# A change to a kernel

A Trainium2 kernel in raw Bass. Each change is traced through the code before it is run; then its result is given, and at the end why.

## The inputs

From the reference program:

~~~python
kernel_name = 'mk_flamingo_gated_d4_seqx_r4_1de105'
~~~

The reference program's inputs, by name, type and shape:

~~~text
x: float32 [16, 128, 256]
ctx_1024: float32 [16, 128, 256]
mask_Bx1xSxS2_ff1: float32 [16, 1, 128, 128]
g_xattn: float32 [4]
g_ffn: float32 [4]
L0_ffn_w_q: float32 [256, 512]
L0_ffn_w_k: float32 [256, 512]
L0_ffn_w_gate: float32 [256, 64]
L0_ffn_value_experts: float32 [8, 8, 256, 64]
L0_ffn_output_experts: float32 [8, 8, 64, 256]
L1_ffn_weight_q: int8 [256, 256]
L1_ffn_weight_scale: float32 [256]
L1_ffn_bias: float32 [256]
L2_xattn_Wq: float32 [256, 256]
L2_xattn_bq: float32 [256]
L2_xattn_Wk: float32 [256, 256]
L2_xattn_bk: float32 [256]
L2_xattn_Wv: float32 [256, 256]
L2_xattn_bv: float32 [256]
L2_xattn_Wp: float32 [256, 256]
L2_xattn_bp: float32 [256]
L2_xattn_r_w_bias: float32 [1, 1, 16, 16]
L2_xattn_r_r_bias: float32 [1, 1, 16, 16]
L2_xattn_Wo: float32 [256, 256]
L2_xattn_bo: float32 [256]
L2_ffn_U1: float32 [256, 64]
L2_ffn_V1: float32 [64, 1024]
L2_ffn_b1: float32 [1024]
L2_ffn_U2: float32 [1024, 64]
L2_ffn_V2: float32 [64, 256]
L2_ffn_b2: float32 [256]
L3_xattn_Wq: float32 [256, 256]
L3_xattn_bq: float32 [256]
L3_xattn_Wk: float32 [256, 256]
L3_xattn_bk: float32 [256]
L3_xattn_Wv: float32 [256, 256]
L3_xattn_bv: float32 [256]
L3_xattn_Wo: float32 [256, 256]
L3_xattn_bo: float32 [256]
L3_ffn_router: float32 [256, 8]
L3_ffn_experts_gate: float32 [8, 256, 128]
L3_ffn_experts_up: float32 [8, 256, 128]
L3_ffn_experts_down: float32 [8, 128, 256]
L3_ffn_shared_gate: float32 [256, 256]
L3_ffn_shared_up: float32 [256, 256]
L3_ffn_shared_down: float32 [256, 256]
~~~

## The kernel

This version passes the check below. Parts that the changes do not touch are left out, as marked.

~~~python
from contextlib import ExitStack
import math
import numpy as np
import concourse.bass as bass
from concourse import mybir
ALU = mybir.AluOpType
ACT = mybir.ActivationFunctionType
AX = mybir.AxisListType
F32 = mybir.dt.float32
F32R = mybir.dt.float32r
BF16 = mybir.dt.bfloat16
I32 = mybir.dt.int32
I8 = mybir.dt.int8
B = 16
# ... lines 15 to 42 left out
    return [2 * bank, 2 * bank + 1, 2 * bank + 8, 2 * bank + 9]
def pair_masks():
    odd = (np.arange(128) // HD) % 2
    return np.stack([1 - odd, odd], axis=1).astype(np.float32)
PRIME = 16
def after(n):
    return n + PRIME
def loads(n, parity, transfers=1):
    return after(n * (8 * transfers) + (16 - 8 * parity) * transfers)
def stores(n, parity):
    return after(n * 8 + (-8 * parity))
def split_product(pe, out, x_parts, w_parts, first, last):
    (x_hi, x_lo), (w_hi, w_lo) = x_parts, w_parts
    pe.matmul(out, x_hi, w_hi, start=first, stop=False)
    pe.matmul(out, x_hi, w_lo, start=False, stop=False)
    return pe.matmul(out, x_lo, w_hi, start=False, stop=last)
def in_three_phases(engine, step):
    step(-1, 1, middle=False, tail=False)
    step(0, 0, tail=False)
# ... lines 62 to 67 stand in the diff
    step(B, 0, ahead=False, front=False, middle=False)
def in_four_phases(engine, step, chunk=lambda b, expert, kind: None):
    step(-1, 1, middle=False, tail=False, end=False)
    step(0, 0, tail=False, end=False)
    chunk(0, 0, 0)
    step(1, 1, end=False)
    chunk(1, 0, 1)
    with engine.Fori(0, (B - 6) // 2) as i:
        step(i * 2 + 2, 0)
        chunk(i * 2 + 2, i + 1, 0)
        step(i * 2 + 3, 1)
        chunk(i * 2 + 3, i + 1, 1)
    step(B - 4, 0)
    chunk(B - 4, B // 2 - 2, 0)
    step(B - 3, 1)
    chunk(B - 3, B // 2 - 2, 1)
    step(B - 2, 0, ahead=False)
    chunk(B - 2, B // 2 - 1, 0)
    step(B - 1, 1, ahead=False, front=False)
    chunk(B - 1, B // 2 - 1, 1)
    step(B, 0, ahead=False, front=False, middle=False)
    step(B + 1, 1, ahead=False, front=False, middle=False, tail=False)
def in_two_phases(engine, step):
    step(-1, 1, main=False)
    with engine.Fori(0, (B - 2) // 2) as i:
# ... lines 93 to 122 left out
class LayerNorm:
    def __init__(self, k, ctx, name):
# ... lines 125 to 127 left out
        sem = lambda n: k.semaphore(ctx, f"{name}_{n}")
# ... lines 129 to 132 left out
        self.rstd_ready, self.xn_ready = sem("rstd"), sem("xn")
# ... lines 134 to 144 left out
    def normalize(self, dve, b, x):
        dve.wait_ge(self.rstd_ready, after(b + 1))
        return dve.tensor_scalar(self.xn[:, :], x, self.mv[:, 0:1], self.rstd[:, :],
                                 ALU.subtract, ALU.mult).then_inc(self.xn_ready, 1)
def stage_retention(k, x_in, x_out, next_weights):
    nc = k.nc
    with ExitStack() as ctx:
        sb = lambda n, s, t=F32: ctx.enter_context(nc.sbuf_tensor("ret_" + n, s, t))
        ps = lambda n, s, t=F32: ctx.enter_context(nc.psum_tensor("ret_" + n, s, t))
        sem = lambda n: k.semaphore(ctx, "ret_" + n)
# ... lines 155 to 161 left out
        ln = LayerNorm(k, ctx, "ret_ln")
# ... lines 163 to 187 left out
        with nc.Block() as block:
            @block.sync
            def _(sp):
                def load_x(n, v):
                    sp.dma_start(x[v][:, :], x_in[n]).then_inc(x_loaded[v], 16)
# ... lines 193 to 199 left out
                def step(b, u, ahead=True, front=True, middle=True, tail=True, end=True):
                    nu = 1 - u
                    if ahead and (not isinstance(b, int) or b + 3 < B):
                        sp.wait_ge(xs_r, after(b + 2))
                        load_x(b + 3, nu)
                        sp.wait_ge(kT_r, after(b + 2))
                        load_transposed(b + 3, nu)
                    if end:
                        sp.wait_ge(xo_r, after(b - 1))
                        sp.dma_start(x_out[b - 2], xo[u][:, :]).then_inc(out_s[u], 16)
                        if not isinstance(b, int) or b < B:
                            load_residual(b, u)
                    if tail and (not isinstance(b, int) or b + 1 < B):
                        sp.wait_ge(pair_r, after(b))
                        load_context(b + 1, nu)
                load_x(0, 0)
                load_x(1, 1)
# ... lines 217 to 229 left out
                def step(b, u, ahead=True, front=True, middle=True, tail=True, end=True):
                    nu = 1 - u
                    if ahead:
                        ln.inverse_root(pool, b + 2)
                    if front:
                        pool.wait_ge(cT_loaded[nu], loads(b + 1, nu))
                        pool.wait_ge(kT_r, after(b + 1))
                        pool.tensor_tensor(k_parts[:, :, :, :], cT[nu][:, :, :, :],
                                           k_rot[:, :, :, :].to_broadcast([128, 2, DT, S]), ALU.mult).then_inc(kp_r, 1)
                        pool.wait_ge(kp_r, after(b + 2))
                        pool.wait_ge(scps_r, after(b * 4))
                        pool.tensor_tensor(kT[nu][:, :, :], k_parts[:, 0], k_parts[:, 1], ALU.add).then_inc(kT_r, 1)
# ... lines 242 to 250 left out
            def _(dve):
                def step(b, u, ahead=True, front=True, middle=True, tail=True, end=True):
# ... lines 253 to 262 left out
                    if middle:
                        if isinstance(b, int) and b == 0:
# ... lines 265 to 293 left out
            def _(act):
                def step(b, u, ahead=True, front=True, middle=True, tail=True, end=True):
                    if front:
                        act.wait_ge(qT_r, after(b + 2))
                        act.wait_ge(scps_r, after(b * 4 + 4))
                        for par in range(2):
                            last = act.activation(qz[:, :, par, :], qT[:, :, :], ACT.Copy, scale=k.pair_mask[:, par:par + 1])
                        last.then_inc(qz_r, 1)
                    if tail:
                        act.wait_ge(pair_r, after(b))
                        act.wait_ge(oT_r, after(b - 1))
                        act.activation(o_even[:, :, :], pair_out[:, :, 0, :], ACT.Copy, scale=k.pair_mask[:, 0:1]).then_inc(even_r, 1)
# ... lines 306 to 308 left out
                def chunk(b, e, kind):
                    if not isinstance(b, int) or b + 2 < B:
                        act.wait_ge(chunk_lo, after(b + 1))
                        next_weights.load_chunk(act, staging, e + 1, kind, staged)
                    if not isinstance(b, int) or b + 1 < B:
# ... lines 314 to 365 left out
class SwitchWeights:
# ... lines 367 to 376 left out
    def load(self, engine):
        for tile, name in ((self.wg, "w_gate"), (self.wq, "w_q"), (self.wk, "w_k")):
            engine.dma_start(tile[:, :, :], self.ins["L0_ffn_" + name].rearrange("(t p) n -> p t n", p=128)).then_inc(self.loaded, 16)
        engine.dma_start(self.causal[:, :], self.ins["c_causal"]).then_inc(self.loaded, 16)
        engine.dma_start(self.rank[:, :, :], self.ins["c_rank"]).then_inc(self.loaded, 16)
    def load_chunk(self, engine, staging, e, kind, loaded):
        if kind == 0:
            engine.dma_start(staging[0][:, :, :], self.ins["w_value"][:, bass.ds(e, 1), :].rearrange(
                "(t p) a n -> p t (a n)", p=128)).then_inc(loaded[0], 16)
        else:
            engine.dma_start(staging[1][:, :, :], self.ins["w_out"][:, bass.ds(e, 1), :, :].rearrange(
# ... lines 388 to 390 left out
def stage_switch_attention(k, x_in, x_out, weights, chosen):
    nc = k.nc
    TOP = 17.33
    with ExitStack() as ctx:
        sb = lambda n, s, t=F32: ctx.enter_context(nc.sbuf_tensor("moa_" + n, s, t))
        ps = lambda n, s, t=F32: ctx.enter_context(nc.psum_tensor("moa_" + n, s, t))
        sem = lambda n: k.semaphore(ctx, "moa_" + n)
# ... lines 398 to 403 left out
        ln = LayerNorm(k, ctx, "moa_ln")
# ... lines 405 to 443 left out
        with nc.Block() as block:
            @block.sync
            def _(sp):
# ... lines 447 to 463 left out
                with sp.Fori(0, B // 2 - 1) as i:
# ... lines 465 to 477 left out
            def _(pool):
# ... lines 479 to 482 left out
                with pool.Fori(0, B) as b:
# ... lines 484 to 622 left out
            def _(pe):
# ... lines 624 to 629 left out
                def step(b, u, front=True, main=True):
# ... lines 631 to 644 left out
                    if front:
                        pe.wait_ge(ln.xn_ready, after(b + 2))
# ... lines 647 to 679 left out
                    elif main:
# ... lines 681 to 702 left out
def stage_distances(k, x_in, dist, later_weights):
    nc = k.nc
    TINY = 1.0e-30
    with ExitStack() as ctx:
        sb = lambda n, s, t=F32: ctx.enter_context(nc.sbuf_tensor("dist_" + n, s, t))
        ps = lambda n, s, t=F32: ctx.enter_context(nc.psum_tensor("dist_" + n, s, t))
        sem = lambda n: k.semaphore(ctx, "dist_" + n)
# ... lines 710 to 712 left out
        ln = LayerNorm(k, ctx, "dist_ln")
# ... lines 714 to 723 left out
        with nc.Block() as block:
            @block.sync
            def _(sp):
                def load_x(n, v):
                    sp.dma_start(x[v][:, :], x_in[n]).then_inc(x_loaded[v], 16)
# ... lines 729 to 731 left out
                def step(b, u, ahead=True, front=True, middle=True, tail=True):
                    nu = 1 - u
                    if ahead and (not isinstance(b, int) or b + 3 < B):
                        sp.wait_ge(ln.xn_ready, after(b + 2))
                        load_x(b + 3, nu)
                        sp.wait_ge(products, after(b + 2))
                        load_context(b + 3, nu)
                    if tail:
                        sp.wait_ge(d_ready, after(b))
                        sp.dma_start(dist[b - 1], d[nu][:, :]).then_inc(d_stored[nu], 16)
                for n in range(2):
                    load_x(n, n)
                    load_context(n, n)
                in_three_phases(sp, step)
# ... lines 746 to 748 left out
            def _(pool):
                k.prime(pool)
                pool.memset(ones[:, :], 1.0).then_inc(ones_set, 1)
                with pool.Fori(0, B) as b:
                    ln.inverse_root(pool, b)
            @block.vector
            def _(dve):
# ... lines 756 to 792 left out
                in_three_phases(dve, step)
            @block.scalar
            def _(act):
                later_weights.load(act)
                def step(b, u, ahead=True, front=True, middle=True, tail=True):
                    nu = 1 - u
                    if front:
                        act.wait_ge(c_loaded[nu], loads(b + 1, nu, 2))
                        act.wait_ge(square, after(b * 3))
                        act.wait_ge(aa_ready, after(b + 1))
                        act.activation(csq[:, :], c[nu][:, :], ACT.Square, accum_out=aa[:, nu:nu + 1]).then_inc(aa_ready, 1)
                        act.wait_ge(products, after(b + 1))
                        act.wait_ge(xT_ps, after(b + 2))
                        act.activation(yT[:, :, :], t_ps[:, 0:D].rearrange("p (t s) -> p t s", s=S), ACT.Copy)
                        act.activation(y2T[:, :, :], t_ps[:, 0:D].rearrange("p (t s) -> p t s", s=S), ACT.Square).then_inc(yT_ready, 1)
                    if middle:
                        act.wait_ge(square, after(b * 3 + 3))
                        act.wait_ge(d_ready, after(b))
                        act.activation(root[:, :], d2[:, :], ACT.Sqrt).then_inc(root_ready, 1)
                in_three_phases(act, step)
            @block.tensor
            def _(pe):
                def step(b, u, ahead=True, front=True, middle=True, tail=True):
                    nu = 1 - u
                    if front:
                        pe.wait_ge(ln.xn_ready, after(b + 2))
                        pe.wait_ge(yT_ready, after(b + 1))
                        for t in range(DT):
                            last = pe.transpose(t_ps[:, 128 * t:128 * t + 128], ln.xn[:, 128 * t:128 * t + 128], k.ident[:, :])
                        last.then_inc(xT_ps, 1)
                        pe.wait_ge(c_loaded[nu], loads(b + 1, nu, 2))
                        pe.wait_ge(yT_ready, after(b + 2))
                        pe.wait_ge(square, after(b * 3 + 2))
                        for t in range(DT):
                            pe.matmul(ab_ps[:, 0:S], cT[nu][:, t, :], yT[:, t, :], start=(t == 0), stop=(t == DT - 1))
                        for t in range(DT):
                            last = pe.matmul(bb_ps[:, 0:S], ones[:, :], y2T[:, t, :], start=(t == 0), stop=(t == DT - 1))
                        last.then_inc(products, 1)
                pe.wait_ge(ones_set, after(1))
                in_three_phases(pe, step)
def stage_warp(k, dist, costs, steps, path):
    nc = k.nc
    with ExitStack() as ctx:
        sb = lambda n, s, t=F32: ctx.enter_context(nc.sbuf_tensor("warp_" + n, s, t))
        ps = lambda n, s, t=F32: ctx.enter_context(nc.psum_tensor("warp_" + n, s, t))
        sem = lambda n: k.semaphore(ctx, "warp_" + n)
# ... lines 839 to 943 left out
def stage_align_int8(k, x_in, path, x_out, later_weights):
# ... lines 945 to 947 left out
    with ExitStack() as ctx:
        sb = lambda n, s, t=F32: ctx.enter_context(nc.sbuf_tensor("int8_" + n, s, t))
        ps = lambda n, s, t=F32: ctx.enter_context(nc.psum_tensor("int8_" + n, s, t))
        sem = lambda n: k.semaphore(ctx, "int8_" + n)
# ... lines 952 to 958 left out
        ln = LayerNorm(k, ctx, "int8_ln")
# ... lines 960 to 969 left out
        with nc.Block() as block:
            @block.sync
            def _(sp):
# ... lines 973 to 976 left out
                def step(b, u, front=True, main=True):
                    if main:
                        if not isinstance(b, int) or b + 2 < B:
                            sp.wait_ge(xa_ready, after(b + 1))
                            load(b + 2, u)
                        sp.wait_ge(xo_ready, after(b + 1))
                        sp.dma_start(x_out[b], xo[u][:, :]).then_inc(x_stored[u], 16)
# ... lines 984 to 992 left out
            def _(pool):
# ... lines 994 to 997 left out
                with pool.Fori(0, B) as b:
# ... lines 999 to 1004 left out
            def _(dve):
                def step(b, u, front=True, main=True):
# ... lines 1007 to 1027 left out
                    if front:
                        ln.normalize(dve, n, xa[:, nu, :])
                        dve.wait_ge(ln.xn_ready, after(n + 1))
# ... lines 1031 to 1046 left out
                def step(b, u, front=True, main=True):
                    nu = 1 - u
                    if front:
                        pe.wait_ge(in_loaded[nu], loads(b + 1, nu, 3))
                        pe.wait_ge(xa_ready, after(b + 1))
                        pe.matmul(e_ps[:, 0:D], p[nu][:, :], c[nu][:, :], start=True, stop=True).then_inc(expanded, 1)
                        if not main:
                            pe.wait_ge(weights_cast, after(2))
                    if main:
                        pe.wait_ge(step_done, after(b * 5 + 5))
                        pe.wait_ge(qT_ready, after(b))
                        for t in range(DT):
                            last = pe.transpose(t_ps[:, 128 * t:128 * t + 128], q[:, 128 * t:128 * t + 128], identb[:, :])
                        last.then_inc(qT_ps, 1)
                    if main:
                        pe.wait_ge(qT_ready, after(b + 1))
                        pe.wait_ge(out_step, after(b * 2))
                        for t in range(DT):
                            last = pe.matmul(a_ps[:, 0:D], qT[:, t, :], w[:, t, :], start=(t == 0), stop=(t == DT - 1))
                        last.then_inc(acc_done, 1)
# ... lines 1067 to 1074 left out
class AttentionWeights:
    def __init__(self, k, ctx, layer, relative):
        sb = lambda n, s: ctx.enter_context(k.nc.sbuf_tensor(f"{layer}_{n}", s, F32))
        self.ins, self.layer, self.relative = k.ins, layer, relative
        self.nc = k.nc
        self.loaded = k.nc.alloc_semaphore(f"{layer}_weights_loaded")
        self.LOADED = 16 * (13 if relative else 8)
# ... lines 1082 to 1084 left out
        if relative:
            self.wp, self.sinT, self.bp = sb("wp", [128, DT, D]), sb("sinT", [128, DT, S]), sb("bp", [128, DT])
            self.rw, self.rr = sb("rw", [128, DT]), sb("rr", [128, DT])
    def load(self, engine):
# ... lines 1089 to 1091 left out
        for tile, name in ((self.wq, "Wq"), (self.wk, "Wk"), (self.wv, "Wv"), (self.wo, "Wo")):
            engine.dma_start(tile[:, :, :], w(name).rearrange("(t p) n -> p t n", p=128)).then_inc(self.loaded, 16)
        with self.nc.allow_non_contiguous_dma(reason="small bias columns"):
            engine.dma_start(self.bq[:, :], column(w("bq"))).then_inc(self.loaded, 16)
            engine.dma_start(self.bk[:, :], column(w("bk"))).then_inc(self.loaded, 16)
            if self.relative:
                engine.dma_start(self.bp[:, :], column(w("bp"))).then_inc(self.loaded, 16)
                engine.dma_start(self.rw[:, :], column(w("r_w_bias").rearrange("a b h d -> (a b h d)"))).then_inc(self.loaded, 16)
                engine.dma_start(self.rr[:, :], column(w("r_r_bias").rearrange("a b h d -> (a b h d)"))).then_inc(self.loaded, 16)
        engine.dma_start(self.bv[:, :], row(w("bv"))).then_inc(self.loaded, 16)
        engine.dma_start(self.bo[:, :], row(w("bo"))).then_inc(self.loaded, 16)
        if self.relative:
            engine.dma_start(self.wp[:, :, :], w("Wp").rearrange("(t p) n -> p t n", p=128)).then_inc(self.loaded, 16)
            engine.dma_start(self.sinT[:, :, :], self.ins["c_sinT"].rearrange("(t p) s -> p t s", p=128)).then_inc(self.loaded, 16)
def stage_attention(k, x_in, x_out, layer, gate, relative, weights, bounce=None):
# ... lines 1107 to 1113 left out
    with ExitStack() as ctx:
        sb = lambda n, s, t=F32: ctx.enter_context(nc.sbuf_tensor(f"{layer}_{n}", s, t))
        ps = lambda n, s, t=F32: ctx.enter_context(nc.psum_tensor(f"{layer}_{n}", s, t))
        sem = lambda n: k.semaphore(ctx, f"{layer}_{n}")
# ... lines 1118 to 1123 left out
        ln = LayerNorm(k, ctx, f"{layer}_ln")
# ... lines 1125 to 1134 left out
        if relative:
# ... lines 1136 to 1148 left out
        if relative:
# ... lines 1150 to 1162 left out
        xT_ps, xT_ready, qk_done, v_done, q_ready, k_ready, v_ready, res_ready = map(sem, (
            "xT_ps", "xT_ready", "qk_done", "v_done", "q_ready", "k_ready", "v_ready", "res_ready"))
# ... lines 1165 to 1169 left out
        if relative:
# ... lines 1171 to 1173 left out
            rel_done, rel_out, mask_ready, att_ready, masked_ready, added = map(sem, (
                "rel_done", "rel_out", "mask_ready", "att_ready", "masked_ready", "added"))
        n_setup = 10 if relative else 4
        with nc.Block() as block:
            @block.sync
            def _(sp):
                def load_x(n, v_):
                    sp.dma_start(x[v_][:, :], x_in[n]).then_inc(x_loaded[v_], 16)
# ... lines 1182 to 1185 left out
                def load_mask(n, v_):
                    sp.dma_start(mask[v_][:, :], k.ins["mask_Bx1xSxS2_ff1"][n, 0]).then_inc(mask_loaded[v_], 16)
                load_x(0, 0)
                load_x(1, 1)
                for v_ in range(2):
                    load_context(v_, v_)
                    load_residual(v_, v_)
                    if relative:
                        load_mask(v_, v_)
                def write_group(b, u, r):
                    group = bounce[u][4 * r * PLANE:4 * (r + 1) * PLANE]
                    sp.wait_ge(rel_out, after(b * 4 + (r + 9)))
                    sp.dma_start(group.rearrange("(i s n) -> s i n", i=4, s=S),
                                 rel[:, 4 * r:4 * r + 4, :]).then_inc(rel_written[r], 16)
                def read_group(b, u, r):
                    group = bounce[u][4 * r * PLANE:4 * (r + 1) * PLANE]
                    sp.wait_ge(rel_written[r], after(b * 16 + 48))
                    sp.dma_start(shifted[:, 4 * r:4 * r + 4, :],
                                 group.rearrange("(i n) -> i n", i=4)[:, S:S + S * S].rearrange(
# ... lines 1205 to 1236 stand in the diff
            def _(pool):
                def bias_residual(n, v_):
                    pool.wait_ge(res_loaded[v_], loads(n, v_))
                    pool.tensor_tensor(res[v_][:, :], res[v_][:, :], gbo[:, :], ALU.add).then_inc(res_ready, 1)
                def step(b, u, ahead=True, front=True, middle=True, tail=True):
                    def add_mask(g):
                        heads = slice(4 * g, 4 * g + 4)
                        pool.wait_ge(masked_ready, after(b * 4 + (g + 1)))
                        pool.tensor_tensor(att[:, heads, :], masked[:, heads, :], mask_add[:, :].unsqueeze(1).to_broadcast([128, 4, S]),
                                           ALU.add).then_inc(added, 1)
                    if ahead:
                        ln.inverse_root(pool, b + 2)
                    if middle and relative:
                        for g in range(4):
                            add_mask(g)
                        bias_residual(b, u)
                    if tail and not relative:
                        bias_residual(b - 1, 1 - u)
                k.prime(pool)
                pool.memset(v[:, :, :, :], 1.0).then_inc(setup, 1)
                if relative:
# ... lines 1258 to 1264 stand in the diff
                    dve.wait_ge(x_loaded[v_], loads(n, v_))
                    ln.statistics(dve, n, x[v_][:, :])
                def normalize(n, v_):
                    dve.wait_ge(xT_ps, after(n))
                    ln.normalize(dve, n, x[v_][:, :])
                def keys(n):
                    dve.wait_ge(k_ready_act, after(n + 1))
                    dve.wait_ge(s_done, after(n * 4))
                    for t in range(DT):
                        last = dve.tensor_scalar(kz[:, t, 0, :], a_ps[:, D + t * S:D + t * S + S], bk[:, t:t + 1],
                                                 k.pair_mask[:, 0:1], ALU.add, ALU.mult)
                    last.then_inc(k_ready, 1)
                def values(n, v_):
                    dve.wait_ge(v_done, after(n + 1))
                    dve.wait_ge(pv_done, after(n - 1))
                    dve.tensor_tensor(heads_of(v[:, v_, :, :])[:, :, :, 0:HD], by_half(v_at), by_half(bv[:, :]),
                                      ALU.add).then_inc(v_ready, 1)
                def over_sums(n):
                    dve.wait_ge(pv_done, after(n + 1))
# ... lines 1284 to 1299 left out
                def step_relative(b, u, ahead=True, front=True, middle=True, tail=True):
                    nu = 1 - u
                    def add_relative(r):
# ... lines 1303 to 1305 left out
                        dve.tensor_tensor(att[:, 4 * r:4 * r + 4, :], s_ps[r][:, :, :],
                                          shifted[:, 4 * r:4 * r + 4, :], ALU.add).then_inc(att_ready, 1)
                    def times_mask(g):
                        heads = slice(4 * g, 4 * g + 4)
                        dve.wait_ge(att_ready, after(b * 4 + (g + 1)))
# ... lines 1311 to 1383 left out
                        copy_transposed(b, 3)
                    if front:
                        maxima(3)
                step = step_relative if relative else step_plain
                step(-2, 0, front=False, middle=False, tail=False)
                dve.wait_ge(weights.loaded, weights.LOADED)
                dve.tensor_scalar(k_bias[:, :], bk[:, :], k.pair_mask[:, 1:2], None, ALU.mult).then_inc(setup, 1)
                dve.tensor_scalar(gbo[:, :], bo[:, :], k.gates[:, gate:gate + 1], None, ALU.mult).then_inc(setup, 1)
                if relative:
                    dve.tensor_tensor(rw[:, :], rw[:, :], bq[:, :], ALU.add).then_inc(bias_sum, 1)
                    dve.tensor_tensor(rr[:, :], rr[:, :], bq[:, :], ALU.add).then_inc(bias_sum, 1)
                    dve.wait_ge(bias_sum, after(2))
                    dve.tensor_scalar(q_bias[:, :], rw[:, :], SCALE, None, ALU.mult).then_inc(setup, 1)
                    dve.tensor_scalar(r_bias[:, :], rr[:, :], SCALE, None, ALU.mult).then_inc(setup, 1)
                    dve.wait_ge(pe_ps, after(1))
                    for t in range(DT):
                        for par in range(2):
                            dve.tensor_scalar(pz[:, t, par, :], a_ps[:, t * S:t * S + S], bp[:, t:t + 1],
# ... lines 1402 to 1408 stand in the diff
                    act.wait_ge(max_ready, after(b * 4 + (g + 1)))
                    act.wait_ge(pT_ps, after(b * 4 + (g - 3)))
                    for j in range(4):
                        h = 4 * g + j
                        last = act.activation(prob[:, h, :], source(h), ACT.Exp, bias=nmax[:, h:h + 1])
                    last.then_inc(prob_ready, 1)
                def copy_outputs(n):
                    act.wait_ge(oT_ps, after(n + 1))
                    act.wait_ge(out_done, after(n))
                    act.activation(oT[:, :, :], oT_at.rearrange("p (t s) -> p t s", s=S), ACT.Copy).then_inc(oT_ready, 1)
                def copy_x(n):
                    act.wait_ge(xT_ps, after(n + 1))
                    act.wait_ge(qk_done, after(n))
                    act.activation(xnT[:, :, :], xT_at.rearrange("p (t s) -> p t s", s=S), ACT.Copy).then_inc(xT_ready, 1)
                def copy_queries(n):
                    act.wait_ge(qk_done, after(n + 1))
                    act.wait_ge(s_done, after(n * 4))
                    for t in range(DT):
                        if relative:
                            act.activation(qrT[:, t, :], a_ps[:, t * S:t * S + S], ACT.Identity, bias=r_bias[:, t:t + 1], scale=SCALE)
                        last = act.activation(qT[:, t, :], a_ps[:, t * S:t * S + S], ACT.Identity, bias=q_bias[:, t:t + 1], scale=SCALE)
                    last.then_inc(q_ready, 1)
                def copy_odd_keys(n):
                    act.wait_ge(qk_done, after(n + 1))
                    act.wait_ge(s_done, after(n * 4))
                    for t in range(DT):
                        last = act.activation(kz[:, t, 1, :], a_ps[:, D + t * S:D + t * S + S], ACT.Identity,
                                              bias=k_bias[:, t:t + 1], scale=k.pair_mask[:, 1:2])
                    last.then_inc(k_ready_act, 1)
                def copy_transposed(b, g):
                    act.wait_ge(pT_ps, after(b * 4 + (g + 1)))
                    act.wait_ge(pv_done, after(b))
                    act.activation(pT[:, 4 * g:4 * g + 4, :], r_ps[0][:, :, :], ACT.Copy).then_inc(pT_ready_act, 1)
                def step_relative(b, u, ahead=True, front=True, middle=True, tail=True):
                    masked_scores = lambda h: att[:, h, :]
# ... lines 1444 to 1450 stand in the diff
                    if middle:
                        exponentials(b, 3, masked_scores)
                    if ahead:
                        copy_queries(b + 2)
                    if middle:
                        copy_transposed(b, 2)
                    if ahead:
                        copy_odd_keys(b + 2)
                        relative_out(0)
                        relative_out(1)
                    if front:
                        exponentials(b + 1, 0, masked_scores)
                    if ahead:
                        relative_out(2)
                        relative_out(3)
                    if middle:
                        copy_outputs(b)
                    if front:
                        exponentials(b + 1, 1, masked_scores)
# ... lines 1470 to 1473 left out
                    if middle:
                        exponentials(b, 1, scores)
                    if tail:
                        copy_transposed(b - 1, 2)
                    if middle:
                        exponentials(b, 2, scores)
                    if front:
                        copy_queries(b + 1)
                        copy_odd_keys(b + 1)
                    if middle:
                        exponentials(b, 3, scores)
                        copy_transposed(b, 0)
                    if tail:
                        copy_outputs(b - 1)
                    if front:
                        exponentials(b + 1, 0, scores)
                    if ahead:
                        copy_x(b + 2)
                act.wait_ge(weights.loaded, weights.LOADED)
# ... lines 1493 to 1499 stand in the diff
                    pe.wait_ge(ln.xn_ready, after(n + 1))
                    if relative:
                        pe.wait_ge(xo_ready, after(n - 2))
                    else:
                        pe.wait_ge(oT_ready, after(n - 2))
                    for t in range(DT):
                        last = pe.transpose(xT_at[:, 128 * t:128 * t + 128], ln.xn[:, 128 * t:128 * t + 128], k.ident[:, :])
                    last.then_inc(xT_ps, 1)
                def queries_and_keys(n, v_):
                    pe.wait_ge(cT_loaded[v_], loads(n, v_))
                    pe.wait_ge(xT_ready, after(n + 1))
                    if relative:
                        pe.wait_ge(v_ready, after(n))
                    for off, wt, src in ((0, wq, xnT), (D, wk, cT[v_])):
                        for m in range(DT):
                            for t in range(DT):
                                last = pe.matmul(a_ps[:, off + m * S:off + m * S + S], wt[:, t, 128 * m:128 * m + 128],
                                                 src[:, t, :], start=(t == 0), stop=(t == DT - 1))
                    last.then_inc(qk_done, 1)
                def project_values(n, v_):
                    if relative:
# ... lines 1521 to 1526 left out
                    last.then_inc(v_done, 1)
# ... lines 1528 to 1550 left out
                def scores(n):
# ... lines 1552 to 1554 left out
                    pe.wait_ge(att_ready if relative else prob_ready, after(n * 4))
# ... lines 1556 to 1633 left out
                    if middle:
                        transpose_probabilities(b, 2)
                    if ahead:
                        transpose_x(b + 2)
                    if middle:
                        transpose_probabilities(b, 3)
                    if tail:
                        if front:
                            pe.wait_ge(v_ready, after(b + 2))
                        project_outputs(b - 1)
                pe.wait_ge(weights.loaded, weights.LOADED)
                for n in range(WARM_UP):
                    pe.matmul(s_ps[n % 4][:, :, :], k.ident[:, :], wk[:, :, :], start=True, stop=True)
                if relative:
                    for m in range(DT):
                        for t in range(DT):
                            last = pe.matmul(a_ps[:, m * S:m * S + S], wp[:, t, 128 * m:128 * m + 128], sinT[:, t, :],
                                             start=(t == 0), stop=(t == DT - 1))
                    last.then_inc(pe_ps, 1)
# ... lines 1653 to 1659 stand in the diff
    def __init__(self, k, ctx):
        sb = lambda n, s: ctx.enter_context(k.nc.sbuf_tensor("lr_" + n, s, F32))
        self.ins = k.ins
        self.loaded = k.nc.alloc_semaphore("lr_weights_loaded")
        self.u1, self.v1 = sb("u1", [128, DT, RANK]), sb("v1", [RANK + 1, FF])
        self.u2, self.v2 = sb("u2", [128, FF // 128, RANK]), sb("v2", [RANK + 1, D])
    def load(self, engine):
        row = lambda a: a.rearrange("(a n) -> a n", a=1)
        engine.dma_start(self.u1[:, :, :], self.ins["L2_ffn_U1"].rearrange("(t p) n -> p t n", p=128)).then_inc(self.loaded, 16)
        engine.dma_start(self.u2[:, :, :], self.ins["L2_ffn_U2"].rearrange("(t p) n -> p t n", p=128)).then_inc(self.loaded, 16)
        engine.dma_start(self.v1[0:RANK, :], self.ins["L2_ffn_V1"]).then_inc(self.loaded, 16)
        engine.dma_start(self.v1[RANK:RANK + 1, :], row(self.ins["L2_ffn_b1"])).then_inc(self.loaded, 16)
        engine.dma_start(self.v2[0:RANK, :], self.ins["L2_ffn_V2"]).then_inc(self.loaded, 16)
        engine.dma_start(self.v2[RANK:RANK + 1, :], row(self.ins["L2_ffn_b2"])).then_inc(self.loaded, 16)
def stage_low_rank_ffn(k, x_in, x_out, weights):
    nc = k.nc
    FT = FF // 128
    with ExitStack() as ctx:
        sb = lambda n, s, t=F32: ctx.enter_context(nc.sbuf_tensor("lr_" + n, s, t))
        ps = lambda n, s, t=F32: ctx.enter_context(nc.psum_tensor("lr_" + n, s, t))
        sem = lambda n: k.semaphore(ctx, "lr_" + n)
# ... lines 1681 to 1684 left out
        ln = LayerNorm(k, ctx, "lr_ln")
# ... lines 1686 to 1694 left out
        with nc.Block() as block:
            @block.sync
            def _(sp):
                def load_x(n, v):
                    sp.dma_start(x[v][:, :], x_in[n]).then_inc(x_loaded[v], 16)
                def load_residual(n, v):
                    sp.dma_start(res[v][:, :], x_in[n]).then_inc(res_loaded[v], 16)
                load_x(0, 0)
                load_x(1, 1)
                load_residual(0, 0)
                load_residual(1, 1)
                def step(b, u, ahead=True, front=True, middle=True, tail=True):
                    nu = 1 - u
                    more = not isinstance(b, int) or b + 3 < B
                    if ahead and more:
                        sp.wait_ge(ln.xn_ready, after(b + 2))
                        load_x(b + 3, nu)
                    if tail:
                        sp.wait_ge(xo_ready, after(b))
                        sp.dma_start(x_out[b - 1], xo[nu][:, :]).then_inc(x_stored[nu], 16)
                        if not isinstance(b, int) or b + 1 < B:
                            load_residual(b + 1, nu)
                in_three_phases(sp, step)
# ... lines 1718 to 1720 left out
            def _(pool):
# ... lines 1722 to 1725 left out
                with pool.Fori(0, B) as b:
                    ln.inverse_root(pool, b)
            @block.vector
            def _(dve):
# ... lines 1730 to 1734 left out
                def step(b, u, ahead=True, front=True, middle=True, tail=True):
                    nu = 1 - u
                    if front:
                        dve.wait_ge(xT_ps, after(b + 2))
                        dve.wait_ge(p_done, after(b + 1))
                        dve.tensor_copy(xnT[:, :, :], t_ps[:, 0:D].rearrange("p (t s) -> p t s", s=S)).then_inc(xT_ready, 1)
                    if ahead:
                        layer_norm(b + 2, u)
                    if front:
                        dve.wait_ge(p_done, after(b + 2))
                        dve.wait_ge(h_done, after(b * 2 + 2))
                        dve.tensor_copy(p[0:RANK, :], p_ps[0:RANK, 0:S]).then_inc(p_ready, 1)
                    if tail:
                        dve.wait_ge(out_done, after(b))
                        dve.wait_ge(res_loaded[nu], loads(b - 1, nu))
                        dve.wait_ge(x_stored[nu], stores(b - 1, nu))
                        dve.scalar_tensor_tensor(xo[nu][:, :], o_ps[:, 0:D], k.gates[:, 6:7], res[nu][:, :],
                                                 ALU.mult, ALU.add).then_inc(xo_ready, 1)
                    if middle:
                        dve.wait_ge(q_done, after(b + 1))
                        dve.wait_ge(out_done, after(b))
                        dve.tensor_copy(q[0:RANK, :], q_ps[0:RANK, 0:S]).then_inc(q_ready, 1)
                layer_norm(0, 0)
                in_three_phases(dve, step)
            @block.scalar
            def _(act):
                with act.Fori(0, B) as b:
# ... lines 1762 to 1768 left out
            def _(pe):
                def step(b, u, ahead=True, front=True, middle=True, tail=True):
                    if front:
                        pe.wait_ge(ln.xn_ready, after(b + 2))
# ... lines 1773 to 1803 left out
                in_three_phases(pe, step)
HE = 128
NT = E + 2
class MixtureWeights:
# ... lines 1808 to 1816 left out
    def load(self, engine):
        w = lambda n: self.ins["L3_ffn_" + n]
        engine.dma_start(self.router[:, :, :], w("router").rearrange("(t p) n -> p t n", p=128)).then_inc(self.loaded, 16)
        for t in range(DT):
            rows = slice(128 * t, 128 * t + 128)
            engine.dma_start(self.gate[:, t, :, :], w("experts_gate")[:, rows, :].rearrange("e p n -> p e n")).then_inc(self.loaded, 16)
            engine.dma_start(self.up[:, t, :, :], w("experts_up")[:, rows, :].rearrange("e p n -> p e n")).then_inc(self.loaded, 16)
        engine.dma_start(self.sgate[:, :, :], w("shared_gate").rearrange("(t p) n -> p t n", p=128)).then_inc(self.loaded, 16)
        engine.dma_start(self.sup[:, :, :], w("shared_up").rearrange("(t p) n -> p t n", p=128)).then_inc(self.loaded, 16)
        engine.dma_start(self.down[:, 0:E, :], w("experts_down").rearrange("e p n -> p e n")).then_inc(self.loaded, 16)
        engine.dma_start(self.down[:, E:NT, :], w("shared_down").rearrange("(t p) n -> p t n", p=128)).then_inc(self.loaded, 16)
def stage_mixture_ffn(k, x_in, x_out, weights):
    nc = k.nc
    with ExitStack() as ctx:
        sb = lambda n, s, t=F32: ctx.enter_context(nc.sbuf_tensor("mix_" + n, s, t))
        ps = lambda n, s, t=F32: ctx.enter_context(nc.psum_tensor("mix_" + n, s, t))
        sem = lambda n: k.semaphore(ctx, "mix_" + n)
# ... lines 1834 to 1838 left out
        ln = LayerNorm(k, ctx, "mix_ln")
# ... lines 1840 to 1865 left out
        with nc.Block() as block:
            @block.sync
            def _(sp):
# ... lines 1869 to 1876 left out
                with sp.Fori(0, B // 2 - 1) as i:
# ... lines 1878 to 1886 left out
            def _(pool):
# ... lines 1888 to 1894 left out
                with pool.Fori(0, B) as b:
# ... lines 1896 to 1979 left out
                def step(b, u, front=True, main=True):
                    if main:
                        act.wait_ge(table_in, after(b))
                        act.activation(table_pull[:, :], k.eps[:, :], ACT.Silu).then_inc(table_in, 1)
                        for j in range(3):
                            act.wait_ge(gu_done, after(b * 3 + (j + 1)))
                            act.wait_ge(hid_ready, after(b * 3))
                            n = 512 if j < 2 else D
                            act.activation(act_g[:, 512 * j:512 * j + n], g_ps[j][:, 0:n], ACT.Silu).then_inc(act_ready, 1)
                    def copy_hidden(j):
                        n = 4 if j < 2 else 2
                        act.wait_ge(hT_ps, after(b * 3 + (j + 1)))
                        act.wait_ge(out_done, after(b))
                        act.activation(hT_hi[:, 4 * j:4 * j + n, :], g_ps[j][:, 0:n * S].rearrange("p (m s) -> p m s", s=S),
                                       ACT.Copy).then_inc(hT_hi_ready, 1)
                    if main:
                        copy_hidden(0)
                        copy_hidden(1)
                    if front:
                        act.wait_ge(xT_ps, after(b + 2))
                        act.wait_ge(gu_done, after(b * 3 + 3))
                        act.activation(xnT_hi[:, :, :], t_ps[:, 0:D].rearrange("p (t s) -> p t s", s=S), ACT.Copy)
                        act.activation(xnT[:, :, :], t_ps[:, 0:D].rearrange("p (t s) -> p t s", s=S), ACT.Copy).then_inc(xT_ready, 1)
                    if main:
                        copy_hidden(2)
# ... lines 2005 to 2009 left out
            def _(pe):
                def step(b, u, front=True, main=True):
# ... lines 2012 to 2030 left out
                    if front:
                        pe.wait_ge(ln.xn_ready, after(b + 2))
# ... lines 2033 to 2056 left out
def build(nc, ins, out):
    k = Kernel(nc, ins, out)
    with ExitStack() as ctx:
        sb = lambda n, s, t=F32: ctx.enter_context(nc.sbuf_tensor(n, s, t))
        sem = lambda n: ctx.enter_context(nc.semaphore(n))
# ... lines 2062 to 2150 left out
~~~

## The check

Each version is built for the chip and then run in the instruction-level simulator with its race detector on. The run must end, and the outputs must be finite and agree with the reference within bounds. A version can fail by a data race, a semaphore race, a deadlock, NaN or inf, wrong values, a read of memory that it has not written, or a refusal by the build. The simulator fills memory that was never written with NaN and refuses most reads of bytes that still belong to an earlier tile. The race detector takes semaphore waits and drains, with what follows from them, as order. Queue order serves between TensorE's matmuls and transposes, except in the row-tile case below; on another engine it does not order a compute instruction's write after an earlier compute instruction's read, whatever the distance. It also counts as data races, when nothing orders them, two engines on one PSUM bank and 32-partition quadrant, reads included; two matmuls from different row tiles of one tiling mode into one bank and quadrant; and two Pool instructions in which different Q7 cores both read or both write the same 16 partitions, the cores being counted from each operand's start partition. A wait on an engine's compute instruction covers its earlier compute instructions. Most reads of SBUF or PSUM bytes last written under another tensor's name are refused, padding included.

## Change 1, to the kernel above

~~~diff
--- before.py
+++ after.py
@@ -62,6 +62,18 @@
     with engine.Fori(0, (B - 4) // 2) as i:
         step(i * 2 + 1, 1)
         step(i * 2 + 2, 0)
+    step(B - 3, 1)
+    step(B - 2, 0, ahead=False)
+    step(B - 1, 1, ahead=False, front=False)
+    step(B, 0, ahead=False, front=False, middle=False)
+def in_deep_phases(engine, step):
+    step(-1, 1, middle=False, tail=False)
+    step(0, 0, tail=False)
+    with engine.Fori(0, (B - 6) // 2) as i:
+        step(i * 2 + 1, 1)
+        step(i * 2 + 2, 0)
+    step(B - 5, 1)
+    step(B - 4, 0)
     step(B - 3, 1)
     step(B - 2, 0, ahead=False)
     step(B - 1, 1, ahead=False, front=False)
@@ -1205,32 +1217,33 @@
                                      "i (s j) -> s i j", s=S)).then_inc(rel_read[r], 16)
                 def step(b, u, ahead=True, front=True, middle=True, tail=True):
                     nu = 1 - u
-                    more = not isinstance(b, int) or -2 < b < B - 3
-                    b_less = not isinstance(b, int) or b + 2 < B
+                    if ahead and (not isinstance(b, int) or b + 4 < B):
+                        sp.wait_ge(ln.xn_ready, after(b + 3))
+                        load_x(b + 4, u)
                     if tail:
                         sp.wait_ge(xo_ready, after(b))
                         sp.dma_start(x_out[b - 1], xo[nu][:, :]).then_inc(x_stored[nu], 16)
                         if not isinstance(b, int) or b + 1 < B:
                             load_residual(b + 1, nu)
-                    if ahead and more:
-                        sp.wait_ge(ln.xn_ready, after(b + 2))
-                        load_x(b + 3, nu)
-                        sp.wait_ge(v_done, after(b + 2))
+                    if ahead and relative:
+                        for r in range(4):
+                            write_group(b, u, r)
+                    if ahead and (not isinstance(b, int) or -2 < b < B - 3):
+                        if relative:
+                            sp.wait_ge(att_ready, after(b * 4 + 8))
+                        else:
+                            sp.wait_ge(v_done, after(b + 2))
                         load_context(b + 3, nu)
-                    if middle and relative and b_less:
+                    elif ahead and relative:
+                        sp.wait_ge(att_ready, after(b * 4 + 8))
+                    if ahead and relative:
+                        for r in range(4):
+                            read_group(b, u, r)
+                    if middle and relative and (not isinstance(b, int) or b + 2 < B):
                         sp.wait_ge(masked_ready, after(b * 4 + 4))
                         load_mask(b + 2, u)
-                    if ahead and relative:
-                        write_group(b, u, 0)
-                        write_group(b, u, 1)
-                        write_group(b, u, 2)
-                        read_group(b, u, 0)
-                        write_group(b, u, 3)
-                        read_group(b, u, 1)
-                        read_group(b, u, 2)
-                        read_group(b, u, 3)
                 step(-2, 0, front=False, middle=False, tail=False)
-                in_three_phases(sp, step)
+                in_deep_phases(sp, step)
                 for u in range(2):
                     sp.wait_ge(x_stored[u], after(16 * B // 2))
             @block.gpsimd
@@ -1258,7 +1271,7 @@
                     pool.memset(rel[:, :, :], 0.0).then_inc(setup, 1)
                 step(-2, 0, front=False, middle=False, tail=False)
                 pool.wait_ge(setup, after(n_setup))
-                in_three_phases(pool, step)
+                in_deep_phases(pool, step)
             @block.vector
             def _(dve):
                 def statistics(n, v_):
@@ -1402,7 +1415,7 @@
                                               k.pair_mask[:, par:par + 1], ALU.add, ALU.mult).then_inc(setup, 1)
                 else:
                     dve.tensor_scalar(q_bias[:, :], bq[:, :], SCALE, None, ALU.mult).then_inc(setup, 1)
-                in_three_phases(dve, step)
+                in_deep_phases(dve, step)
             @block.scalar
             def _(act):
                 def exponentials(b, g, source):
@@ -1444,7 +1457,6 @@
                     def relative_out(r):
                         act.wait_ge(rel_done, after(b * 4 + (r + 9)))
                         act.wait_ge(rel_written[r], after(b * 16 + 32))
-                        act.wait_ge(att_ready, after(b * 4 + (r + 5)))
                         act.activation(rel[:, 4 * r:4 * r + 4, 1:S + 1], r_ps[r % 2][:, :, :], ACT.Copy).then_inc(rel_out, 1)
                     if ahead:
                         copy_x(b + 2)
@@ -1493,7 +1505,7 @@
                 act.wait_ge(setup, after(n_setup))
                 step = step_relative if relative else step_plain
                 step(-2, 0, front=False, middle=False, tail=False)
-                in_three_phases(act, step)
+                in_deep_phases(act, step)
             @block.tensor
             def _(pe):
                 def transpose_x(n):
@@ -1653,7 +1665,7 @@
                 pe.wait_ge(setup, after(n_setup))
                 step = step_relative if relative else step_plain
                 step(-2, 0, front=False, middle=False, tail=False)
-                in_three_phases(pe, step)
+                in_deep_phases(pe, step)
 FF, RANK = 1024, 64
 class LowRankWeights:
     LOADED = 16 * 6
~~~

### Trace

1. Hunks in order.
   - `in_deep_phases` is new: steps -1 and 0, a loop of `(B - 6) // 2` pairs, then steps B-5 to B.
   - SP `step`: `load_x(b + 4, u)` replaces `load_x(b + 3, nu)`. All four `write_group` calls come before any `read_group`. `load_context` follows them and, when relative, waits on `att_ready` instead of `v_done`. The four `read_group` calls come next and `load_mask` is last.
   - Pool, DVE, ACT and PE of the attention stage move to `in_deep_phases`.
   - ACT `relative_out` loses its wait on `att_ready`.

2. Trip counts, B = 16. The old order gives -1, 0, the loop 1..12, then 13..16. The new loop has (16-6)//2 = 5 pairs, b = 1..10, then 11, 12, 13, 14, 15, 16. The steps and parities are the same (11 with u=1, 12 with u=0), and flags at 13..16 are unchanged. Inside the loop b is symbolic, so guards of the form `not isinstance(b, int) or ...` are open. The largest load there is b+4 = 14, which is in range. Step 11 loads 15; step 12 fails `b + 4 < B`. With the old loop, b = 12 would have asked for item 16, which is what the new phases avoid.

3. Coverage of x. SP preloads 0 and 1. Step -2 (u=0) loads 2 into x[0], step -1 (u=1) loads 3 into x[1], step 0 loads 4, and step 11 loads 15. Items 0..15 are each loaded once, in order per slot. `loads(2, 0)` = 16+16+16 = 48, that is the prime plus two transfers, so the counts still match.

4. Is x[u] free? It held item b+2. The wait is `xn_ready >= after(b + 3)`, which is normalize(b+2). At step -2 that is after(1), normalize(0). Statistics of that item read x earlier on the same DVE queue and are covered. DVE had passed `x_loaded[u]` for b+2 before normalizing, so the next +16 cannot meet that older wait. The residual has its own `res` tile.

5. Can this earlier wait block SP? Normalize(b+2) needs `xT_ps >= after(b+2)`, i.e. transpose_x(b+1). That waits on `xo_ready >= after(b-1)` or `oT_ready >= after(b-1)`, i.e. items up to b-2. Those need residual b-2 and the store of b-4, both issued at SP step b-3. It also needs inverse_root(b+2) on Pool and x(b+2), now issued at SP step b-2. Behind the wait in step b lie the store of b-1, residual b+1, context b+3, rel item b+2 and mask b+2. None feeds normalize(b+2). First trip: x(0) is preloaded, so the wait at step -2 can be met.

6. Removed ACT wait: `att_ready >= after(b*4 + r+5)` meant add_relative(r) of item b+1. What did it protect?
   - `rel`: its readers are the DMAs of write_group. `rel_written[r] >= after(b*16+32)` remains, the full count of the b+2 earlier writes. At b=-1 it is after(16), one write. Closed.
   - `r_ps[r % 2]`: `rel_done` stays as the guard for the read.
   - `s_ps`: PE `scores(n)` keeps its own `att_ready >= after(n*4)`.
   - `shifted` and `bounce` were protected through SP's wait on `rel_out`, and need their own check.

7. `shifted`. The new SP wait `att_ready >= after(b*4 + 8)` = after(4(b+2)) covers all four groups of items up to b+1, before any read_group of item b+2. In steps where the context branch is taken, the relative arm has this same wait; otherwise the `elif` gives it. Step -2: after(0), no earlier item. Step -1: after(4), item 0. Step 13 is the last with ahead (`-2 < b < B - 3` is false): the `elif` arm would apply, but phases give ahead=True at 13, so it does wait, after(60), items up to 14. Every read is guarded.

8. `bounce[u]`. Step b writes where step b-2's item (item b) was read. SP step b-1 already waited after(4(b+1)), i.e. add_relative of item b, which consumes that read. DVE's wait on `rel_read` is in left-out lines 1303 to 1305; the diff does not touch it. Step 0 writes bounce[0], read at step -2; step -1 waited for item 0. Ordered. The same wait keeps the next `rel_read[r]` increment behind DVE's wait for the previous one.

9. RAW through DRAM: each read waits `rel_written[r] >= after(b*16+48)`. At b=-2 that is after(16), the full count of the first write. The Trainium skill's DMA page says two DMAs on one queue are not ordered and only the full increment shows landed data; this wait is the full increment.

10. Context without `v_done` when relative. load_context(b+3, nu) overwrites cT[nu] of item b+1, read by queries_and_keys(b+1) and project_values(b+1). Does `att_ready` cover the value projection? PE order of it and scores is in left-out lines, so test another chain. SP has just passed `rel_out >= after(b*4 + r+9)`, item b+2. ACT gave that after copy_queries(b+2), which waited `qk_done >= after(b+3)`. PE's queries_and_keys(b+2) first waits, when relative, `v_ready >= after(n)` with n=b+2, so values(b+1) is done, and that waited `v_done >= after(b+2)`. The removed wait is thus implied. b=-1: qk(1) waits after(1), values(0). Closed on printed lines. The plain arm keeps `v_done`.

11. Deadlock from later context. Context(b+2) now follows rel_out(b+1, 3) and att(b) in SP step b-1. Its user queries_and_keys(b+2) also waits `xT_ready >= after(b+3)`, from ACT copy_x(b+2) in ACT step b, after relative_out(3) and exponentials(b, 0) of ACT step b-1. Nothing behind that matmul can be needed by those ACT instructions. exponentials(b, 0) needs Pool add_mask(b, 0), which follows inverse_root(b+2) in Pool's queue. It needs x(b+2), issued at SP step b-2: earlier than before.

12. Deadlock from later mask. Mask(b) is now issued at the end of SP step b-2, after rel_out(b), att(b-1) and reads of item b. rel_out(b, 2) follows exponentials(b-1, 0), which needs mask b-1, from SP step b-3. att(b-1) needs rel reads of b-1, also step b-3. No wait leads back to mask b. WAR on mask is still `masked_ready >= after(b*4+4)`.

13. Order of reads: read 0 now waits for write 3 and att of group 3. Item b+1's group 3 needs the reads of the previous step. No cycle forms.

14. Legality: the diff adds no buffer, bank or operand form. The added loads have the same shapes as the old ones.

15. Weighing: the riskiest accesses are the reads into `shifted` after ACT's wait was dropped, closed by SP's `att_ready >= after(b*4 + 8)`, and the cT overwrite, closed through `rel_out` and `v_ready`. The remaining uncertainty sits in the left-out DVE and PE order. The forecast is that the version passes.

Verdict before the run: it passes the check (chance of passing: 88 in 100).

### Result

The version passed the check. It also gave the right result on a Trainium2 chip.

## Why change 1 passed

A near version deadlocked:

~~~text
DeadlockException: Deadlock detected!
simulate(): machine quiescent with 40 timeline(s) still parked — deadlock:
  core 0 I-5110: parked on SemWait { wait: SyncWait { sync_type: semaphore, id: 134, ant_name: Some("L2_rel_out"), wait_mode: sem_ge_imm, wait_value: Some(21), wait_reg: None }, receive_overhead_ns: 0 }
  core 0 I-5398: parked on SemWait { wait: SyncWait { sync_type: semaphore, id: 239, ant_name: Some("L2_ln_mean_var"), wait_mode: sem_ge_imm, wait_value: Some(19), wait_reg: None }, receive_overhead_ns: 35 }
[cut]
~~~

From that version to this one (the hunks that bear on the fault; 4 others are left out):

~~~diff
--- before.py
+++ after.py
@@ -63,4 +63,16 @@
         step(i * 2 + 1, 1)
         step(i * 2 + 2, 0)
+    step(B - 3, 1)
+    step(B - 2, 0, ahead=False)
+    step(B - 1, 1, ahead=False, front=False)
+    step(B, 0, ahead=False, front=False, middle=False)
+def in_deep_phases(engine, step):
+    step(-1, 1, middle=False, tail=False)
+    step(0, 0, tail=False)
+    with engine.Fori(0, (B - 6) // 2) as i:
+        step(i * 2 + 1, 1)
+        step(i * 2 + 2, 0)
+    step(B - 5, 1)
+    step(B - 4, 0)
     step(B - 3, 1)
     step(B - 2, 0, ahead=False)
@@ -1206,6 +1218,7 @@
                 def step(b, u, ahead=True, front=True, middle=True, tail=True):
                     nu = 1 - u
-                    more = not isinstance(b, int) or -2 < b < B - 3
-                    b_less = not isinstance(b, int) or b + 2 < B
+                    if ahead and (not isinstance(b, int) or b + 4 < B):
+                        sp.wait_ge(ln.xn_ready, after(b + 3))
+                        load_x(b + 4, u)
                     if tail:
                         sp.wait_ge(xo_ready, after(b))
@@ -1214,26 +1227,22 @@
                             load_residual(b + 1, nu)
                     if ahead and relative:
-                        write_group(b, u, 0)
-                    if ahead and more:
-                        sp.wait_ge(ln.xn_ready, after(b + 2))
-                        load_x(b + 3, nu)
+                        for r in range(4):
+                            write_group(b, u, r)
+                    if ahead and (not isinstance(b, int) or -2 < b < B - 3):
+                        if relative:
+                            sp.wait_ge(att_ready, after(b * 4 + 8))
+                        else:
+                            sp.wait_ge(v_done, after(b + 2))
+                        load_context(b + 3, nu)
+                    elif ahead and relative:
+                        sp.wait_ge(att_ready, after(b * 4 + 8))
                     if ahead and relative:
-                        write_group(b, u, 1)
-                    if ahead and more:
-                        sp.wait_ge(v_done, after(b + 2))
-                        load_context(b + 3, nu)
-                    if ahead and relative:
-                        write_group(b, u, 2)
-                        read_group(b, u, 0)
-                        write_group(b, u, 3)
-                        read_group(b, u, 1)
-                    if middle and relative and b_less:
+                        for r in range(4):
+                            read_group(b, u, r)
+                    if middle and relative and (not isinstance(b, int) or b + 2 < B):
                         sp.wait_ge(masked_ready, after(b * 4 + 4))
                         load_mask(b + 2, u)
-                    if ahead and relative:
-                        read_group(b, u, 2)
-                        read_group(b, u, 3)
                 step(-2, 0, front=False, middle=False, tail=False)
-                in_three_phases(sp, step)
+                in_deep_phases(sp, step)
                 for u in range(2):
                     sp.wait_ge(x_stored[u], after(16 * B // 2))
@@ -1449,5 +1458,4 @@
                         act.wait_ge(rel_done, after(b * 4 + (r + 9)))
                         act.wait_ge(rel_written[r], after(b * 16 + 32))
-                        act.wait_ge(att_ready, after(b * 4 + (r + 5)))
                         act.activation(rel[:, 4 * r:4 * r + 4, 1:S + 1], r_ps[r % 2][:, :, :], ACT.Copy).then_inc(rel_out, 1)
                     if ahead:
~~~

The most breakable point is where SP issues x relative to its waits on `rel_out`. The near run shows this.

One timeline there is parked on `L2_rel_out` at 21 = 16 + 5. In `write_group`, `after(b * 4 + (r + 9))` equals that at b = -1, r = 0. The near SP placed `write_group(b, u, 0)` ahead of `load_x(b + 3, nu)`, so x of item 2 stood behind this wait. The other timeline is parked on `L2_ln_mean_var` at 19, the third statistics, item 2, which needs that x.

The likely return path runs through ACT. Its `relative_out(0)` in step -1 waits `att_ready` for group 0 of item 0, which DVE reaches only after the statistics of item 2. DVE's order is left out.

In this version `load_x(b + 4, u)` heads the step, so x of item 2 is issued in step -2, before any `rel_out` wait. The kernel before the change was protected by `load_x(b + 3, nu)` standing before every `write_group`.

Loading one item further ahead needs `in_deep_phases`, since a symbolic b = 12 would request item 16. ACT's `att_ready` wait is also gone. `shifted` stays safe through SP's `sp.wait_ge(att_ready, after(b * 4 + 8))`. The deciding rule comes from the code: a queue blocked in a wait issues nothing behind it.

The trace in hindsight. The forecast was right. Steps 5 and 11 decided it: they place x(b+2) at SP step b-2, ahead of the `rel_out` waits, which is the link the near version lacked. Step 2 explains why the loop had to be shortened, and steps 7 and 10 close the dropped waits.



Steps 8, 11 and 13 lean on left-out DVE or PE order. The pass settles for the simulator that no cycle forms through the later context and mask loads. Removing ACT's wait alone, or moving x alone, was not run.

To carry over. When an in-order DMA queue gains or moves a wait on a late product, list the loads queued behind it and check in the prologue steps whether that product needs one of them. When a load moves one item further ahead, recount the symbolic loop's last trip as well.
